# A change to a kernel

A Trainium2 kernel in raw Bass. Each change is traced through the code before it is run; then its result is given, and at the end why.

## The inputs

From the reference program:

~~~python
kernel_name = 'mk_hybrid_d1_jaxref_r8_b95f43'
~~~

The reference program's inputs, by name, type and shape:

~~~text
L0_attn_a_x: float32 [16, 256, 128]
L0_attn_a_Wq: float32 [128, 128]
L0_attn_a_Wk: float32 [128, 128]
L0_attn_a_Wv: float32 [128, 128]
L0_attn_a_Wbeta: float32 [64, 128]
L0_attn_a_bbeta: float32 [64]
L0_attn_a_Wmix: float32 [64, 128]
L0_attn_a_bmix: float32 [64]
L0_attn_a_Wout: float32 [128, 128]
L0_attn_a_bout: float32 [128]
L0_attn_a_ln_g: float32 [128]
L0_attn_a_ln_b: float32 [128]
L0_attn_b_Wq: float32 [128, 128]
L0_attn_b_bq: float32 [128]
L0_attn_b_Wk: float32 [128, 8]
L0_attn_b_bk: float32 [8]
L0_attn_b_Wv: float32 [128, 8]
L0_attn_b_bv: float32 [8]
L0_attn_b_Wo: float32 [128, 128]
L0_attn_b_bo: float32 [128]
L0_ffn_Wg: float32 [8, 128, 512]
L0_ffn_Wu: float32 [8, 128, 512]
L0_ffn_Wd: float32 [8, 512, 128]
~~~

## The kernel

This version passes the check below. Parts that the changes do not touch are left out, as marked.

~~~python
from collections import namedtuple
from contextlib import ExitStack
import numpy as np
import concourse.bass as bass
from concourse import mybir
F32 = mybir.dt.float32
F32R = mybir.dt.float32r
BF16 = mybir.dt.bfloat16
ALU = mybir.AluOpType
ACT = mybir.ActivationFunctionType
AX = mybir.AxisListType
P = 128
# ... lines 13 to 15 left out
NT = NSEQ * SEQ // TOK
# ... lines 17 to 83 left out
class Tile:
    def __init__(self, n, p):
        self.n, self.p = n, p
    def __add__(self, k):
        return Tile(self.n + k, (self.p + k) % 2)
    def real(self):
        return not isinstance(self.n, int) or 0 <= self.n < NT
def after(eng, sem, n):
    if not (isinstance(n, int) and n <= 0):
        eng.wait_ge(sem, n)
def run_steps(eng, step):
    for n in (-1, 0, 1):
        step(Tile(n, n % 2))
    with eng.Fori(1, NT // 2 - 1) as i:
        step(Tile(2 * i, 0))
        step(Tile(2 * i + 1, 1))
    for n in (NT - 2, NT - 1, NT):
        step(Tile(n, n % 2))
def program(nc, a_x, a_Wq, a_Wk, a_Wv, a_Wbeta, a_bbeta, a_Wmix, a_bmix, a_Wout, a_bout, a_ln_g, a_ln_b,
            b_Wq, b_bq, b_Wk, b_bk, b_Wv, b_bv, b_Wo, b_bo, f_Wg, f_Wu, f_Wd, consts, out):
    ctx = ExitStack()
    with ctx:
# ... lines 106 to 143 left out
        XN = sb("XN", [P, 2, SUB, C])
# ... lines 145 to 227 left out
        ld = sems("ld", "x0 x1 x tables_a tables_b wa wb ba bb")
# ... lines 229 to 233 left out
        A = sems("a", "u_k u_q ex_k ex_q re_k re_q phi_k phi_q clip scaled beta scan prod0 prod1 num den dp rc wgt rep "
                      "rs ay y z zsum st2 mv2 ve2 rstd2 zn zg zb done")
# ... lines 236 to 239 left out
        n_a, n_b = norm_of(0), norm_of(2)
# ... lines 241 to 243 left out
        B = sems("b", "u_q u_k hi lo v_ready v_used st_ready st_used kst_ready kst_used row_ready row_used nmh nml "
                      "q2_ready q2_used t_ready t_used pl vhi pv os turn oc ro o ot otc out done")
        FSEMS = "wload0 wload1 wh wl gate up sil mul hh hl d acc ys back done zero"
# ... lines 247 to 262 left out
        def pairs(eng, step, n=NT):
            step(Tile(0, 0))
            step(Tile(1, 1))
            with eng.Fori(1, n // 2) as i:
                step(Tile(2 * i, 0))
                step(Tile(2 * i + 1, 1))
        def quads(eng, step, n=NT):
            for k in range(4):
                step(Tile(k, k % 2))
            with eng.Fori(2, n // 2) as i:
                step(Tile(2 * i, 0))
                step(Tile(2 * i + 1, 1))
        def norm_stats(v, s, t):
            n = s.base + t.n
            after(v, s.mv, SUB * (n - 1))
            for i in range(SUB):
                v.bn_stats(ST[:, t.p, i, :], X[:, t.n, i, :]).then_inc(s.st, 1)
            after(v, s.st, SUB * (n + 1))
            after(v, s.ve, n - 1)
            after(v, s.xn, SUB * (n - 1))
            carry(v)
            for i in range(SUB):
                v.bn_aggr(MV[:, t.p, i, :], ST[:, t.p, i, :]).then_inc(s.mv, 1)
        def norm_rstd(g, s, t):
            n = s.base + t.n
            after(g, s.mv, SUB * (n + 1))
            after(g, s.rstd, n - 1)
            carry(g)
            g.tensor_scalar(VE[:, t.p, :], MV[:, t.p, :, 1], LN_EPS, None, ALU.add).then_inc(s.ve, 1)
            after(g, s.ve, n + 1)
            after(g, s.xn, SUB * (n - 1))
            g.tensor_tensor(RSTD[:, t.p, :], VE[:, t.p, :], HALF[:, :], ALU.pow).then_inc(s.rstd, 1)
        def norm_apply(v, s, t, dst=XN):
            n = s.base + t.n
            after(v, s.rstd, n + 1)
            after(v, s.tp, n - 1)
            for i in range(SUB):
                v.tensor_scalar(dst[:, t.p, i, :], X[:, t.n, i, :], MV[:, t.p, i, 0:1], RSTD[:, t.p, i:i + 1],
                                ALU.subtract, ALU.mult).then_inc(s.xn, 1)
# ... lines 302 to 308 left out
        def meanwhile(t, stage, tiles):
            if isinstance(t.n, int) and t.n == NT:
                for n in tiles:
                    stage(Tile(n, n % 2))
        def first_norm_dve(v, t):
            nxt, old = t + 1, t + -1
            if nxt.real():
                v.wait_ge(A.done, nxt.n + 1)
                norm_stats(v, f[0], nxt)
            if t.real():
                norm_apply(v, f[0], t, XF)
# ... lines 320 to 324 left out
        def early_stats(v, t):
            n = NT + t.n
            v.wait_ge(B.done, SPT * (t.n + 1))
# ... lines 328 to 351 left out
        LAST = Tile(NT - 1, (NT - 1) % 2)
        def early_tile(t, b, k):
            if isinstance(t.n, int) and (t.n, b) == (NT, SPT - 1) and 0 <= k - PV_LAG < NT - 1:
                return Tile(k - PV_LAG, (k - PV_LAG) % 2)
# ... lines 356 to 373 left out
        def live(t, b, back):
            return not isinstance(t.n, int) or 0 <= t.n * SPT + b - back < NSEQ
# ... lines 376 to 381 left out
        ffn_starts = ((A.done, NT), (B.done, NSEQ))
# ... lines 383 to 399 left out
        def _(sp):
            for i, w in enumerate((a_Wq, a_Wk, a_Wv, a_Wbeta, a_Wmix, a_Wout)):
                sp.dma_start(WRAW[0:w.shape[0], i, :], w).then_inc(ld.wa, 16)
            sp.dma_start(CST[:, 0:CB], consts[:, 0:CB]).then_inc(ld.tables_a, 16)
            sp.dma_start(X[:, 0, :, :], x_tok[:, 0]).then_inc(ld.x0, 16)
            row = lambda v: v.rearrange("(a n) -> a n", a=1)
            sp.dma_start(BAH[:, 0, :], a_bbeta.rearrange("(h m) -> h m", m=MA)).then_inc(ld.ba, 16)
            sp.dma_start(BAH[:, 1, :], a_bmix.rearrange("(h m) -> h m", m=MA)).then_inc(ld.ba, 16)
            sp.dma_start(BROW[:, 0:C], row(a_bout)).then_inc(ld.ba, 16)
            sp.dma_start(GB[:, 0, :], row(a_ln_g).broadcast_to([P, C])).then_inc(ld.ba, 16)
            sp.dma_start(GB[:, 1, :], row(a_ln_b).broadcast_to([P, C])).then_inc(ld.ba, 16)
            for n in range(1, NT):
                sp.dma_start(X[:, n, :, :], x_tok[:, n]).then_inc(ld.x1 if n == 1 else ld.x, 16)
            sp.dma_start(CST[:, CB:], consts[:, CB:]).then_inc(ld.tables_b, 16)
            sp.dma_start(BROW[:, C:2 * C], row(b_bo)).then_inc(ld.bb, 16)
            sp.dma_start(BROW[:, 2 * C:], row(b_bv)).then_inc(ld.bb, 16)
            sp.dma_start(WOB[:, :], b_Wo).then_inc(ld.bb, 16)
# ... lines 417 to 421 left out
            sp.dma_start(WQB[:, :], b_Wq).then_inc(ld.wb, 16)
            sp.dma_start(WKB[:, :], b_Wk).then_inc(ld.wb, 16)
            sp.dma_start(WVB[:, :], b_Wv).then_inc(ld.wb, 16)
            sp.dma_start(BRAW[:, 0:C], row(b_bq)).then_inc(ld.wb, 16)
            sp.dma_start(BRAW[:, C:], row(b_bk)).then_inc(ld.wb, 16)
# ... lines 427 to 434 left out
            for n in range(NT):
                sp.wait_ge(f[1].done, n + 1)
# ... lines 437 to 456 left out
        def _(g):
            g.memset(ONES[:, :], 1.0).then_inc(pr.ones, 1)
            g.memset(HALF[:, :], -0.5).then_inc(pr.ones, 1)
            def leave(old):
# ... lines 461 to 465 left out
                g.tensor_tensor(X[:, old.n, :, :], X[:, old.n, :, :], ZN[:, :, :], ALU.add).then_inc(A.done, 1)
            def step(t):
                nxt, old = t + 1, t + -1
                if nxt.real():
                    norm_rstd(g, n_a, nxt)
# ... lines 471 to 476 left out
                        after(g, A.phi_k if name == "k" else A.phi_q, t.n)
                        g.tensor_tensor(U[:, k, :], R1[:, k, :], R2[:, k, :],
                                        ALU.add).then_inc(A.u_k if name == "k" else A.u_q, 1)
                    after(g, a_used["b0"], t.n + 1)
                    after(g, a_used["b1"], t.n + 1)
                    carry(g)
                    g.tensor_scalar(TB[:, :, :], TB[:, :, :], 2 * BMAX - 1, 2 * BMIN - 1,
                                    ALU.min, ALU.max).then_inc(A.clip, 1)
                    after(g, A.clip, t.n + 1)
                    after(g, A.scan, 2 * 5 * t.n)
                    carry(g)
                    g.tensor_scalar(BETA[:, :, :], TB[:, :, :], 0.5, 0.5, ALU.mult, ALU.add).then_inc(A.scaled, 1)
                    after(g, A.scaled, t.n + 1)
                    carry(g)
                    g.memset(BETA[:, :, 0::SEQ], 0.0).then_inc(A.beta, 1)
                older = t + -2
                if older.real():
                    leave(older)
                if not t.real() and t.n == NT:
                    split_lo(g, f[0], 0, 0)
                if old.real():
                    after(g, A.ay, 2 * (old.n + 1))
                    after(g, A.z, old.n - 1)
                    g.tensor_tensor(Y[:, old.p, :], AY[:, 0, :], AY[:, 1, :], ALU.add).then_inc(A.y, 1)
                meanwhile(t, first_rstd, (3,))
                if t.real():
                    after(g, A.scan, 2 * 5 * (t.n + 1))
                    after(g, A.phi_q, t.n + 1)
                    g.tensor_tensor(S[:, 1, :, :], S[:, 1, :, :], spread(PQ[:, t.p, :], 5),
                                    ALU.mult).then_inc(A.prod1, 1)
                if old.real():
                    after(g, A.mv2, SUB * (old.n + 1))
                    after(g, A.rstd2, old.n)
                    carry(g)
                    g.tensor_scalar(VE2[:, :], MV2[:, :, 1], LN_EPS, None, ALU.add).then_inc(A.ve2, 1)
                    after(g, A.ve2, old.n + 1)
                    after(g, A.zn, SUB * old.n)
                    g.tensor_tensor(RSTD2[:, :], VE2[:, :], HALF[:, :], ALU.pow).then_inc(A.rstd2, 1)
                meanwhile(t, first_rstd, (4, 5))
            def first_rstd(t):
                norm_rstd(g, f[0], t)
            g.wait_ge(ld.ba, 80)
            run_steps(g, step)
            leave(LAST)
            for n in (6, 7):
                first_rstd(Tile(n, n % 2))
            ffn_pool(g, 0)
            g.wait_ge(ld.wb, 80)
            hd = lambda k: WB[:, k, :].rearrange("p (h d) -> p h d", d=DB)
            wq = WQB[:, :].rearrange("p (h d) -> p h d", d=DB)
            half = DB // 2
            g.tensor_copy(WB[:, 0, :], WQB[:, :]).then_inc(pr.wb, 1)
            g.tensor_copy(hd(1)[:, :, 0:half], wq[:, :, half:DB]).then_inc(pr.wb, 1)
            g.tensor_copy(hd(1)[:, :, half:DB], wq[:, :, 0:half]).then_inc(pr.wb, 1)
            g.tensor_copy(hd(2), spread(WKB[:, :], HB)).then_inc(pr.wb, 1)
            g.tensor_copy(hd(3)[:, :, 0:half], spread(WKB[:, half:DB], HB)).then_inc(pr.wb, 1)
            g.tensor_copy(hd(3)[:, :, half:DB], spread(WKB[:, 0:half], HB)).then_inc(pr.wb, 1)
            g.wait_ge(pr.wb, 6)
            g.tensor_copy(WBH[:, :, :], WB[:, :, :]).then_inc(pr.wb, 1)
            g.tensor_copy(WVH[:, :], WVB[:, :]).then_inc(pr.wb, 1)
            g.wait_ge(pr.wb, 8)
            g.tensor_tensor(WBL[:, :, :], WB[:, :, :], WBH[:, :, :].bitcast(F32), ALU.subtract).then_inc(pr.wb, 1)
            g.tensor_tensor(WVL[:, :], WVB[:, :], WVH[:, :].bitcast(F32), ALU.subtract).then_inc(pr.wb, 1)
            g.wait_ge(ld.tables_b, 16)
            for j in range(NJ):
                g.tensor_copy(SELR[:, j, :], cst(f"qhi_{j}")).then_inc(pr.selr, 1)
                g.tensor_copy(SELR[:, NJ + j, :], cst(f"qlo_{j}")).then_inc(pr.selr, 1)
            for k, name in enumerate(("khi", "klo", "kone", "ident")):
                g.tensor_copy(SELR[:, 2 * NJ + k, :], cst(name)).then_inc(pr.selr, 1)
            for k, name in enumerate(("mask_rows", "mask_cols", "ident")):
                g.tensor_copy(MASKB[:, k, :], cst(name)).then_inc(pr.selr, 1)
            g.tensor_copy(ONESR[:, 0:P], ONES[0:1, :]).then_inc(pr.selr, 1)
            for k in range(1, SUB):
                g.tensor_copy(ONESR[:, k * P:(k + 1) * P], ONES[0:1, :]).then_inc(pr.selr, 1)
            g.wait_ge(ld.bb, 48)
            br = lambda k: BQKR[:, k, :].rearrange("p (h d) -> p h d", d=DB)
            bq = BRAW[:, 0:C].rearrange("p (h d) -> p h d", d=DB)
            g.tensor_copy(BQKR[:, 0, :], BRAW[:, 0:C]).then_inc(pr.bqkr, 1)
            g.tensor_copy(br(1)[:, :, 0:half], bq[:, :, half:DB]).then_inc(pr.bqkr, 1)
            g.tensor_copy(br(1)[:, :, half:DB], bq[:, :, 0:half]).then_inc(pr.bqkr, 1)
            g.tensor_copy(br(2), spread(BRAW[:, C:], HB)).then_inc(pr.bqkr, 1)
            g.tensor_copy(br(3)[:, :, 0:half], spread(BRAW[:, C + half:], HB)).then_inc(pr.bqkr, 1)
            g.tensor_copy(br(3)[:, :, half:DB], spread(BRAW[:, C:C + half], HB)).then_inc(pr.bqkr, 1)
            g.wait_ge(f[0].done, NT)
            def slot(t, b):
                nxt = t + 1
                for k in range(UNITS):
                    unit = unit_at(t, b, k, T_LAG)
                    if unit:
                        o, _, _, u = unit
                        q = UNITS * o + u
                        after(g, B.t_used, 2 * (q + 1))
                        after(g, B.pv, q - RING + 1)
                        g.tensor_tensor(PL[:, u % RING, :], PT[:, u % RING, :], PH[:, u % RING, :].bitcast(F32),
                                        ALU.subtract).then_inc(B.pl, 1)
                    if (t + 2).real() and (b, k) == (1, 11):
                        norm_rstd(g, n_b, t + 2)
                    if (t + -2).real() and (b, k) == (0, 5):
                        early_rstd(g, t + -2)
                    if isinstance(t.n, int) and (t.n, b, k) == (NT, 1, 4):
                        g.wait_ge(B.pv, UNITS * NSEQ)
                        split_lo(g, f[1], 0, 0)
                    if nxt.real() and (b, k) in ((0, 9), (1, 1)):
                        i, name = (0, "q") if b == 0 else (1, "k")
                        after(g, b_used[name], nxt.n + 1)
                        after(g, b_used[name + "s"], nxt.n + 1)
                        after(g, B.hi, 2 * nxt.n)
                        after(g, B.lo, 2 * nxt.n)
                        g.tensor_tensor(QK[:, i, :], B1[:, i, :], B2[:, i, :],
                                        ALU.add).then_inc(B.u_q if i == 0 else B.u_k, 1)
            norm_rstd(g, n_b, Tile(0, 0))
            run_slots(g, slot)
            ffn_pool(g, 1)
        def ffn_act(act, i):
            s = f[i]
            act.wait_ge(*ffn_starts[i])
            if i == 1:
                norm_hi(act, s, LAST, bank[6 + LAST.p], XTH[:, LAST.n, :])
            act.sem_inc(s.sil, 2)
            def hi(m, k):
                act.wait_ge(s.mul, m * FC + k + 3)
                act.activation(HH[:, k, :], HF[:, k, :], ACT.Copy).then_inc(s.hh, 1)
            def tile(m):
                for k in range(FC):
                    act.wait_ge(s.gate, m * FC + k + 1)
                    act.wait_ge(s.mul, m * FC + k + 1)
                    act.activation(SG[:, k % 2, :], bank[k % 2], ACT.Silu).then_inc(s.sil, 1)
                    if k >= 1:
                        hi(m, k - 1)
                hi(m, FC - 1)
            with act.Fori(0, (NE - 1) * NT // 2) as h:
                tile(2 * h)
                tile(2 * h + 1)
            def stage(t):
                after(act, s.acc, 2 + NT * (NE - 1) + t.n + 1)
                after(act, s.back, t.n - 1)
                act.activation(YS[:, t.p, :], YACC[:, t.n, :], ACT.Copy).then_inc(s.ys, 1)
            def last(t):
                tile((NE - 1) * NT + t.n)
                if (t + -1).real():
                    stage(t + -1)
            quads(act, last)
            stage(LAST)
        @block.scalar
        def _(act):
            for k in range(6):
                w = P if k in (0, 1, 2, 5) else HA * MA
                act.wait_ge(pr.wt, k + 1)
                act.activation(WT[:, k, 0:w], bank[k][:, 0:w], ACT.Copy).then_inc(pr.wtc, 1)
            act.wait_ge(pr.ba, 1)
            act.activation(BA[:, :, :], bank[6][:, 0:2 * MA].rearrange("p (a m) -> p a m", a=2), ACT.Copy,
                           scale=0.5).then_inc(pr.ba, 1)
            def step(t):
                nxt, old = t + 1, t + -1
                if t.real():
                    for k, name in enumerate("kq"):
                        u, ex, re, phi = ((A.u_k, A.ex_k, A.re_k, A.phi_k), (A.u_q, A.ex_q, A.re_q, A.phi_q))[k]
                        act.wait_ge(u, t.n + 1)
                        after(act, phi, t.n)
                        act.activation(EX[:, k, :], U[:, k, :], ACT.Exp).then_inc(ex, 1)
                        act.wait_ge(ex, t.n + 1)
                        act.activation(U[:, k, :], U[:, k, :], ACT.Relu).then_inc(re, 1)
                    for m in range(MA):
                        act.wait_ge(a_ready[f"b{m}"], t.n + 1)
                        after(act, A.scaled, t.n)
                        act.activation(TB[:, m, :], bank[PBANK[f"b{m}"]], ACT.Tanh, bias=BA[:, 0, m:m + 1],
                                       scale=0.5).then_inc(a_used[f"b{m}"], 1)
                    act.wait_ge(a_ready["mx"], t.n + 1)
                    after(act, A.wgt, t.n - 1)
                    act.activation(MIX[:, t.p, :], bank[PBANK["mx"]][:, 0:SEQ], ACT.Tanh, bias=BMIXD[:, 1:2],
                                   scale=0.5).then_inc(a_used["mx"], 1)
                meanwhile(t, lambda w: first_hi(act, f[0], w.n), (0,))
                meanwhile(t, first_norm, (0, 1))
                meanwhile(t, lambda w: first_hi(act, f[0], w.n), (1,))
                if old.real():
                    for m in range(MA):
                        act.wait_ge(A.rep, 2 * old.n + m + 1)
                        after(act, A.ay, 2 * old.n)
                        act.activation(RS[:, m, :], bank[7], ACT.Copy).then_inc(A.rs, 1)
                meanwhile(t, first_norm, range(2, NT))
                if nxt.real():
                    after(act, a_ready["v3"], nxt.n - 1)
                    norm_hi(act, n_a, nxt, bank[0], XH[:, nxt.p, :])
            def first_norm(t):
                norm_hi(act, f[0], t, bank[t.p], XTH[:, t.n, :])
            act.wait_ge(pr.bmix, 2)
            run_steps(act, step)
            ffn_act(act, 0)
            def prepare(nxt, b, k):
                if (b, k) == (0, 4):
                    after(act, B.v_ready, nxt.n - 1)
                    norm_hi(act, n_b, nxt, bank[6], XH[:, nxt.p, :])
                if (b, k) in ((1, 0), (1, 4)):
                    i = k // 4
# ... lines 671 to 683 left out
            def slot(t, b):
                nxt = t + 1
                n = t.n * SPT + b
                for k in range(UNITS):
# ... lines 688 to 706 left out
                    if isinstance(t.n, int) and (t.n, b, k) == (NT, 1, 3):
# ... lines 708 to 730 left out
            act.wait_ge(f[0].done, NT)
# ... lines 732 to 735 left out
        def ffn_pe(pe, i):
# ... lines 737 to 767 left out
            def back(t):
                after(pe, s.ys, t.n + 1)
                after(pe, s.done, t.n - 1)
# ... lines 771 to 789 left out
            def last(t):
                tile((NE - 1) * NT + t.n, t.n, 1, t.p, 0 if isinstance(t.n, int) and t.n == 0 else 1)
# ... lines 792 to 799 left out
        def _(pe):
            pe.wait_ge(ld.tables_a, 16)
            pe.wait_ge(ld.wa, 96)
# ... lines 803 to 850 left out
            def step(t):
                nxt, old = t + 1, t + -1
                if t.real():
                    pe.wait_ge(n_a.lo, t.n + 1)
# ... lines 855 to 879 left out
                if nxt.real():
                    after(pe, n_a.lo, nxt.n)
                    norm_turn(pe, n_a, nxt, bank[0])
            pe.wait_ge(ld.ba, 80)
# ... lines 884 to 944 left out
            def turn_sums(o, ob, a, more):
                if a == 0:
                    pe.wait_ge(B.os, 2 * (o + 1))
                    after(pe, B.done, o)
# ... lines 949 to 979 left out
            def project_b(nxt, i):
                pe.wait_ge(n_b.lo, n_b.base + nxt.n + 1)
# ... lines 982 to 1007 left out
            def slot(t, b):
# ... lines 1009 to 1011 left out
                for k in range(UNITS):
# ... lines 1013 to 1022 left out
                    if k == T_LAG - 1 and has1:
# ... lines 1024 to 1029 left out
                        after(pe, B.done, n - 2)
                        stack2(n - 1, op, 1 - b, 1)
                    if nxt.real():
                        if k == 3 and has1:
                            pe.wait_ge(B.q2_used, 2 * n - 1)
                        if (b, k) == (0, 3):
                            if t.real():
                                pe.wait_ge(B.kst_used, t.n + 1)
                            norm_turn(pe, n_b, nxt, bank[6])
# ... lines 1039 to 1043 left out
                            query_stack(nxt, k - 5)
                        if (b, k) == (1, 10):
                            key_stack(nxt)
                    early = early_tile(t, b, k)
                    if early:
                        pe.wait_ge(B.row_used, UNITS * NSEQ)
                        after(pe, f[1].lo, f[1].base + early.n - 1 if early.n >= 2 else 0)
                        early_turn(pe, early, bank[early.p])
                    unit = unit_at(t, b, k, PV_LAG)
                    if unit:
                        values(*unit)
                    if has2:
                        if k == OUT_STEP:
                            turn_sums(n - 2, b, 0, has1)
                        if k == OUT_STEP + 1:
                            turn_sums(n - 2, b, 1, has1)
                        if k == OUT_STEP + 3:
                            turn_out(n - 2, b)
                        if k == OUT_STEP + 5:
                            project_out(n - 2, b)
            pe.wait_ge(f[0].done, NT)
            pe.wait_ge(pr.bqkr, 6)
            for k in range(4):
                m = pe.matmul(bank[7][:, k:k + 1], BQKR[0:1, k, :], ONES[0:1, 0:1], start=True, stop=True)
            m.then_inc(pr.bqk, 1)
            pe.wait_ge(pr.bqk, 2)
            pe.wait_ge(pr.selr, 2 * NJ + 4 + 3 + SUB)
            pe.wait_ge(pr.wb, 10)
            pe.wait_ge(pr.zero, 6)
            run_slots(pe, slot)
            ffn_pe(pe, 1)
        def ffn_dve(v, i):
            s = f[i]
            v.wait_ge(*ffn_starts[i])
            if i == 1:
                early_stats(v, LAST)
                early_apply(v, LAST)
                norm_lo(v, s, LAST, bank[6 + LAST.p], XTH[:, LAST.n, :], XTL[:, LAST.n, :])
            v.sem_inc(s.mul, 2)
            v.sem_inc(s.acc, 2)
            v.wait_ge(s.zero, 1)
            def mul(m, k):
                v.wait_ge(s.up, m * FC + k + 1)
                v.wait_ge(s.sil, m * FC + k + 3)
                v.wait_ge(s.d, m * FC + k + 1)
                v.tensor_tensor(HF[:, k, :], SG[:, k % 2, :], bank[2 + k % 2], ALU.mult).then_inc(s.mul, 1)
            def lo(m, k):
                v.wait_ge(s.hh, m * FC + k + 1)
                v.tensor_tensor(HL[:, k, :], HF[:, k, :], HH[:, k, :].bitcast(F32), ALU.subtract).then_inc(s.hl, 1)
            def add(m, t, p):
                v.wait_ge(s.d, (m + 2) * FC)
                v.tensor_tensor(YACC[:, t, :], YACC[:, t, :], bank[4 + p], ALU.add).then_inc(s.acc, 1)
            def tile(m, p, before):
                mul(m, 0)
                mul(m, 1)
                lo(m, 0)
                if before is not None:
                    add(m - 1, before, 1 - p)
                mul(m, 2)
                lo(m, 1)
                mul(m, 3)
                lo(m, 2)
                lo(m, 3)
            def residual(t):
                after(v, s.back, t.n + 1)
                v.tensor_tensor(X[:, t.n, :, :], X[:, t.n, :, :], by_sub(bank[6 + t.p]), ALU.add).then_inc(s.done, 1)
            def expert(e, u, before):
                first = (2 * e + u) * NT
                tile(first, 0, before)
                tile(first + 1, 1, 0)
                with v.Fori(1, NT // 2) as h:
                    tile(first + 2 * h, 0, 2 * h - 1)
                    tile(first + 2 * h + 1, 1, 2 * h)
            expert(0, 0, None)
            expert(0, 1, NT - 1)
            with v.Fori(1, NE // 2 - 1) as e:
                expert(e, 0, NT - 1)
                expert(e, 1, NT - 1)
            expert(NE // 2 - 1, 0, NT - 1)
            def last(t):
# ... lines 1124 to 1138 stand in the diff
            hd = lambda k: WT[:, k, :].rearrange("p (h d) -> p d h", d=DA)
            dh = lambda k: LA[:, k, :].rearrange("p (d h) -> p d h", d=DA)
            for k, w in ((0, 1), (2, 0)):
                v.tensor_copy(dh(k), hd(w)).then_inc(pr.la, 1)
                v.tensor_copy(dh(k + 1)[:, 0:2, :], hd(w)[:, 2:4, :]).then_inc(pr.la, 1)
                v.tensor_copy(dh(k + 1)[:, 2:4, :], hd(w)[:, 0:2, :]).then_inc(pr.la, 1)
            for c in range(DA):
                v.tensor_copy(dh(4 + c), spread(hd(2)[:, c, :], DA)).then_inc(pr.la, 1)
            for m in range(MA):
                hm = WT[:, 3, 0:HA * MA].rearrange("p (h m) -> p m h", m=MA)
                v.tensor_copy(dh(8 + m), spread(hm[:, m, :], DA)).then_inc(pr.la, 1)
            hm = WT[:, 4, 0:HA * MA].rearrange("p (h m) -> p m h", m=MA)
            for b in range(SPT):
                dst = LA[:, 10 + b, :].rearrange("p (b m h) -> p b m h", b=SPT, m=MA)
                for m in range(MA):
                    v.tensor_tensor(dst[:, b, m, :], hm[:, m, :], hm[:, 1 - m, :], ALU.subtract).then_inc(pr.la, 1)
            v.wait_ge(pr.la, 17)
            v.tensor_copy(LAH[:, :, :], LA[:, :, :]).then_inc(pr.la, 1)
            v.wait_ge(pr.la, 18)
            v.tensor_tensor(LAL[:, :, :], LA[:, :, :], LAH[:, :, :].bitcast(F32), ALU.subtract).then_inc(pr.la, 1)
            v.tensor_scalar(WOUT[:, :], WT[:, 5, :], 0.5, None, ALU.mult).then_inc(pr.wout, 1)
            v.wait_ge(pr.ba, 2)
            v.tensor_tensor(BMIXD[:, 0:1], BA[:, 1, 0:1], BA[:, 1, 1:2], ALU.subtract).then_inc(pr.bmix, 1)
            v.wait_ge(pr.bmix, 1)
            v.tensor_scalar(BMIXD[:, 1:2], BMIXD[:, 0:1], cst("sign"), None, ALU.mult).then_inc(pr.bmix, 1)
            def rope_part(t, k, name, table, dst):
                v.wait_ge(a_ready[name], t.n + 1)
                after(v, (A.u_k, A.u_q)[k], t.n)
                v.tensor_tensor(seqs(dst), seqs(bank[PBANK[name]]), spread(cst(table), SPT),
                                ALU.mult).then_inc(a_used[name], 1)
            def phi(t, k):
                v.wait_ge((A.re_k, A.re_q)[k], t.n + 1)
                if k == 0:
                    after(v, A.scan, 10 * t.n)
                else:
                    after(v, A.prod0, t.n - 1)
                    after(v, A.prod1, t.n - 1)
                v.scalar_tensor_tensor(KV[:, 4, :] if k == 0 else PQ[:, t.p, :], EX[:, k, :], 1.0, U[:, k, :],
                                       ALU.min, ALU.add).then_inc((A.phi_k, A.phi_q)[k], 1)
            def weighted(old, m):
                v.wait_ge(A.rs, 2 * old.n + m + 1)
# ... lines 1180 to 1191 stand in the diff
                v.wait_ge(A.rstd2, t.n + 1)
                after(v, A.done, t.n)
                for k in range(SUB):
                    v.tensor_scalar(ZN[:, k, :], Z[:, k, :], MV2[:, k, 0:1], RSTD2[:, k:k + 1], ALU.subtract,
                                    ALU.mult).then_inc(A.zn, 1)
            def scans(t, m):
                v.wait_ge(A.beta, t.n + 1)
                v.wait_ge(a_used["v3"], t.n + 1)
                after(v, A.den, t.n)
                after(v, A.num, 2 * (t.n - 1) + m + 1)
                for c in range(5):
                    v.tensor_tensor_scan(S[:, m, c, :], BETA[:, m, :], KV[:, c, :], 0.0, ALU.mult,
                                         ALU.add).then_inc(A.scan, 1)
            def step(t):
                nxt, old = t + 1, t + -1
                if t.real():
                    rope_part(t, 0, "k", "cos_a", R1[:, 0, :])
                    rope_part(t, 0, "ks", "sin_a", R2[:, 0, :])
                    rope_part(t, 1, "q", "cos_a", R1[:, 1, :])
                    rope_part(t, 1, "qs", "sin_a", R2[:, 1, :])
                if (t + -2).real():
                    normalise_z(t + -2)
                meanwhile(t, first_norm, (-1, 0, 1))
                if old.real():
                    v.wait_ge(A.den, old.n + 1)
                    v.tensor_scalar(DP[:, :], bank[4][:, 0:SEQ], DEN_EPS, None, ALU.add).then_inc(A.dp, 1)
                    v.wait_ge(A.dp, old.n + 1)
                    v.reciprocal(RC[:, :], DP[:, :]).then_inc(A.rc, 1)
                    v.wait_ge(A.rc, old.n + 1)
                    v.wait_ge(a_used["mx"], old.n + 1)
                    v.scalar_tensor_tensor(WGT[:, :], MIX[:, old.p, :], 1.0, RC[:, :], ALU.add,
                                           ALU.mult).then_inc(A.wgt, 1)
                if t.real():
                    phi(t, 0)
                    phi(t, 1)
                for c in range(DA):
                    if t.real():
                        v.wait_ge(A.phi_k, t.n + 1)
                        v.wait_ge(a_ready[f"v{c}"], t.n + 1)
                        v.tensor_tensor(KV[:, c, :], KV[:, 4, :], bank[PBANK[f"v{c}"]],
                                        ALU.mult).then_inc(a_used[f"v{c}"], 1)
                if old.real():
                    weighted(old, 0)
                if t.real():
                    scans(t, 0)
                if old.real():
                    weighted(old, 1)
                meanwhile(t, first_norm, (2,))
                if t.real():
                    v.wait_ge(A.scan, 10 * t.n + 5)
                    v.wait_ge(A.phi_q, t.n + 1)
                    v.tensor_tensor(S[:, 0, :, :], S[:, 0, :, :], spread(PQ[:, t.p, :], 5),
                                    ALU.mult).then_inc(A.prod0, 1)
                    scans(t, 1)
                if old.real():
                    v.wait_ge(A.z, old.n + 1)
                    after(v, A.zn, SUB * old.n)
                    v.tensor_tensor(Z[:, :, :], XN[:, old.p, :, :], by_sub(bank[4]), ALU.add).then_inc(A.zsum, 1)
                    v.wait_ge(A.zsum, old.n + 1)
                    after(v, A.mv2, SUB * old.n)
                    for k in range(SUB):
                        v.bn_stats(ST2[:, k, :], Z[:, k, :]).then_inc(A.st2, 1)
                    v.wait_ge(A.st2, SUB * (old.n + 1))
                    carry(v)
                    for k in range(SUB):
                        v.bn_aggr(MV2[:, k, :], ST2[:, k, :]).then_inc(A.mv2, 1)
                meanwhile(t, first_norm, (3, 4))
                if nxt.real():
                    after(v, A.zsum, nxt.n - 1)
                    norm_apply(v, n_a, nxt)
                if (t + 2).real():
                    stats_a(t + 2)
                if nxt.real():
# ... lines 1265 to 1271 stand in the diff
                first_norm(Tile(n, n % 2))
            ffn_dve(v, 0)
            def maximum(t, b, k):
                n = t.n * SPT + b
                after(v, B.nml, 2 * (n - 1))
                v.wait_ge(B.row_ready, UNITS * n + k + 1)
                if k < NG:
                    dst, src = NM[:, b, 0, NJ * k:NJ * (k + 1)], r3(bank[k % 2], NJ)
                else:
                    h = 2 * (k - NG)
                    dst, src = NM[:, b, 1, h:h + 2], r3(bank[k % 2], 2)
                v.tensor_reduce(dst, src, AX.X, ALU.max, negate=True).then_inc(B.row_used, 1)
            def split_maxima(t, b):
                n = t.n * SPT + b
                v.wait_ge(B.row_used, UNITS * (n + 1))
                after(v, B.q2_ready, 2 * (n - 1))
                dst = lambda a, r: NMP[:, b, a, :, :].rearrange("p j (g r) -> p g j r", g=NG)[:, :, :, r]
                src = lambda a: NM[:, b, a, :].rearrange("p (g j) -> p g j", g=NG)
                for a in range(2):
                    v.tensor_copy(dst(a, 3 * DB), src(a)).then_inc(B.nmh, 1)
                v.wait_ge(B.nmh, 2 * (n + 1))
                for a in range(2):
                    v.tensor_tensor(dst(a, 3 * DB + 1), src(a), dst(a, 3 * DB).bitcast(F32),
                                    ALU.subtract).then_inc(B.nml, 1)
            def gather_sums(o, a):
                v.wait_ge(B.turn, 2 * o + a + 1)
                acc = bank[7].rearrange("p (j g r) -> p g j r", j=NJ, g=NG)
                after(v, B.o, o)
                ro = RO[:, a, :].rearrange("p (g j) -> p g j", g=NG)
                v.reciprocal(ro, acc[:, :, :, DB]).then_inc(B.ro, 1)
                v.wait_ge(B.ro, 2 * o + a + 1)
                ro = bass.AP(ro.tensor, ro.offset, [*ro.ap, [0, DB]])
                for i in range(2):
                    at = i * (DB + 1)
                    v.tensor_tensor(OC[:, i, a, :, :, :], acc[:, :, :, at:at + DB], ro, ALU.mult).then_inc(B.oc, 1)
            def normalise(o, ob):
                v.wait_ge(B.oc, 4 * (o + 1))
                after(v, B.ot, o - 1)
                oc = lambda i: OC[:, i, :, :, :, :].rearrange("p a g j c -> p (a g j c)")
                v.tensor_tensor(OB[:, ob, :, :].rearrange("p a c -> p (a c)"), oc(0), oc(1), ALU.add).then_inc(B.o, 1)
            def residual_b(n, t_n, b):
                v.wait_ge(B.out, n + 1)
                xs = X[:, t_n, 2 * b:2 * b + 2, :]
                v.tensor_tensor(xs, xs, bank[7][:, 0:2 * C].rearrange("p (a c) -> p a c", a=2),
                                ALU.add).then_inc(B.done, 1)
            def rope_b(t, k, name, table, dst, bias):
                v.wait_ge(b_ready[name], t.n + 1)
                after(v, (B.u_q, B.u_k)[k], t.n)
                v.scalar_tensor_tensor(seqs(dst), seqs(bank[6]), bias, spread(cst(table), SPT), ALU.add,
                                       ALU.mult).then_inc(b_used[name], 1)
            def split_b(nxt, i):
                v.wait_ge(B.hi, 2 * nxt.n + i + 1)
                after(v, B.kst_ready, nxt.n)
                v.tensor_tensor(QKL[:, i, :], QK[:, i, :], QKH[:, i, :].bitcast(F32), ALU.subtract).then_inc(B.lo, 1)
            def split_v(nxt):
                src = bank[6][:, 0:SUB * DB].rearrange("p (s c) -> p s c", s=SUB)
                part = lambda c: VS[:, nxt.p, :, VAT + c:VAT + c + DB]
                v.wait_ge(B.v_ready, nxt.n + 1)
                after(v, B.pv, 2 * UNITS * (nxt.n - 1))
                v.tensor_copy(part(0), src).then_inc(B.vhi, 1)
                v.wait_ge(B.vhi, nxt.n + 1)
                v.tensor_tensor(part(DB + 1), src, part(0).bitcast(F32),
                                ALU.subtract).then_inc(B.v_used, 1)
            def slot(t, b):
                nxt = t + 1
                n = t.n * SPT + b
                for k in range(UNITS):
                    if nxt.real():
                        if (b, k) == (0, 6):
                            rope_b(nxt, 0, "q", "cos_b", B1[:, 0, :], BQK[:, 0:1])
                        if (b, k) == (0, 8):
                            rope_b(nxt, 0, "qs", "sin_b", B2[:, 0, :], BQK[:, 1:2])
                        if (b, k) == (0, 10):
                            rope_b(nxt, 1, "k", "cos_b", B1[:, 1, :], BQK[:, 2:3])
                        if (b, k) == (1, 0):
                            rope_b(nxt, 1, "ks", "sin_b", B2[:, 1, :], BQK[:, 3:4])
                    if live(t, b, 2):
                        if k in (OUT_STEP + 1, OUT_STEP + 2):
                            gather_sums(n - 2, k - OUT_STEP - 1)
                        if k == OUT_STEP + 2:
                            normalise(n - 2, b)
                        if k == OUT_STEP + 6:
                            residual_b(n - 2, t.n - 1, b)
# ... lines 1355 to 1361 stand in the diff
                            norm_lo(v, n_b, nxt, bank[6], XH[:, nxt.p, :], XL[:, nxt.p, :])
                        if (b, k) == (1, 2):
                            split_b(nxt, 0)
                        if (b, k) == (1, 4):
                            split_v(nxt)
                        if (b, k) == (1, 5):
                            split_b(nxt, 1)
                    if (t + 2).real() and (b, k) == (1, 10):
                        norm_stats(v, n_b, t + 2)
                    early = early_tile(t, b, k)
                    if early:
                        norm_lo(v, f[1], early, bank[early.p], XTH[:, early.n, :], XTL[:, early.n, :])
                    if (t + -2).real() and (b, k) == (0, 3):
                        early_stats(v, t + -2)
                    if (t + -2).real() and (b, k) == (0, 7):
                        early_apply(v, t + -2)
# ... lines 1378 to 1384 stand in the diff
            ffn_dve(v, 1)
_INS = ["L0_attn_a_" + n for n in "x Wq Wk Wv Wbeta bbeta Wmix bmix Wout bout ln_g ln_b".split()] + \
       ["L0_attn_b_" + n for n in "Wq bq Wk bk Wv bv Wo bo".split()] + ["L0_ffn_" + n for n in "Wg Wu Wd".split()]
def kernel(**inputs):
    import numpy as _np
    import concourse.bacc as _bacc
    from concourse import mybir as _mybir
    from concourse.bass_utils import run_bass_kernel_spmd as _run
    nc = _bacc.Bacc("TRN2", target_bir_lowering=False, num_devices=1)
    arrays, args = {}, []
    for name in _INS:
        a = _np.ascontiguousarray(inputs[name])
        arrays[f"in_{name}_dram"] = a
        args.append(nc.dram_tensor(f"in_{name}_dram", a.shape, _mybir.dt.from_np(a.dtype), kind="ExternalInput").ap())
    tables = _np.concatenate(list(_C.values()), axis=1)
    arrays["in_tables_dram"] = tables
    args.append(nc.dram_tensor("in_tables_dram", tables.shape, _mybir.dt.float32, kind="ExternalInput").ap())
    shape = inputs["L0_attn_a_x"].shape
    args.append(nc.dram_tensor("out_0_dram", shape, _mybir.dt.float32, kind="ExternalOutput").ap())
    program(nc, *args)
    r = _run(nc, [arrays], core_ids=[0])
    return r.results[0]["out_0_dram"]
~~~

## The check

Each version is built for the chip and then run in the instruction-level simulator with its race detector on. The run must end, and the outputs must be finite and agree with the reference within bounds. A version can fail by a data race, a semaphore race, a deadlock, NaN or inf, wrong values, a read of memory that it has not written, or a refusal by the build. The simulator fills memory that was never written with NaN and refuses most reads of bytes that still belong to an earlier tile.

## Change 1, to the kernel above

~~~diff
--- before.py
+++ after.py
@@ -1124,15 +1124,27 @@
                 tile((NE - 1) * NT + t.n, t.p, NT - 1 if isinstance(t.n, int) and t.n == 0 else t.n - 1)
                 if (t + -2).real():
                     residual(t + -2)
+                if i == 0 and isinstance(t.n, int) and t.n == 3:
+                    v.wait_ge(s.done, 1)
+                    norm_stats(v, n_b, Tile(0, 0))
             quads(v, last)
+            if i == 0:
+                norm_apply(v, n_b, Tile(0, 0))
             add(NE * NT - 1, NT - 1, 1)
             residual(LAST + -1)
             residual(LAST)
         @block.vector
         def _(v):
+            def stats_a(t):
+                if isinstance(t.n, int) and t.n < 2:
+                    v.wait_ge((ld.x0, ld.x1)[t.n], 16)
+                else:
+                    v.wait_ge(ld.x, 16 * (NT - 2))
+                norm_stats(v, n_a, t)
             v.wait_ge(ld.wa, 96)
             v.tensor_copy(LA[:, 0, :].rearrange("p (c h) -> p c h", c=DA),
                           WRAW[:, 5, :].rearrange("p (h c) -> p c h", c=DA)).then_inc(pr.wout, 1)
+            stats_a(Tile(0, 0))
             v.wait_ge(pr.wtc, 6)
             v.memset(LA[:, 10:12, :], 0.0).then_inc(pr.la, 1)
             v.wait_ge(pr.la, 1)
@@ -1180,12 +1192,6 @@
                 v.wait_ge(A.num, 2 * old.n + m + 1)
                 after(v, A.y, old.n)
                 v.tensor_tensor(AY[:, m, :], RS[:, m, :], bank[5 + m], ALU.mult).then_inc(A.ay, 1)
-            def stats_a(t):
-                if isinstance(t.n, int) and t.n < 2:
-                    v.wait_ge((ld.x0, ld.x1)[t.n], 16)
-                else:
-                    v.wait_ge(ld.x, 16 * (NT - 2))
-                norm_stats(v, n_a, t)
             def first_norm(t):
                 first_norm_dve(v, t)
             def normalise_z(t):
@@ -1265,7 +1271,6 @@
                     after(v, a_ready["v3"], nxt.n - 1)
                     norm_lo(v, n_a, nxt, bank[0], XH[:, nxt.p, :], XL[:, nxt.p, :])
             v.wait_ge(pr.ones, 2)
-            stats_a(Tile(0, 0))
             run_steps(v, step)
             normalise_z(LAST)
             for n in range(5, NT + 1):
@@ -1355,7 +1360,7 @@
                     if t.real():
                         maximum(t, b, k)
                     if nxt.real():
-                        if (b, k) == (0, 0):
+                        if (b, k) == (0, 0) and t.real():
                             norm_apply(v, n_b, nxt)
                         if (b, k) == (0, 4):
                             after(v, B.v_ready, nxt.n - 1)
@@ -1378,7 +1383,6 @@
                 if t.real():
                     split_maxima(t, b)
             v.wait_ge(f[0].done, NT)
-            norm_stats(v, n_b, Tile(0, 0))
             v.wait_ge(pr.zero, 6)
             v.wait_ge(pr.bqk, 2)
             run_slots(v, slot)
~~~

### Trace

1. The hunks in order.
 - `ffn_dve.last`: for `i == 0`, static `t.n == 3`, adds `v.wait_ge(s.done, 1)` and `norm_stats(v, n_b, Tile(0, 0))` (X[:,0], ST[:,0], MV[:,0], semaphores st, mv).
 - After `quads(v, last)`: for `i == 0`, adds `norm_apply(v, n_b, Tile(0, 0))` (waits rstd, tp; writes XN[:,0]; increments xn), ahead of the last `add` and two `residual`s.
 - Vector block: `stats_a` is defined earlier, and `stats_a(Tile(0, 0))` runs after the first WOUT copy instead of after `pr.ones`; the old definition and call go.
 - `slot`: the (0,0) `norm_apply(v, n_b, nxt)` now needs `t.real()`.
 - The old `norm_stats(v, n_b, Tile(0, 0))` after `v.wait_ge(f[0].done, NT)` goes.

2. Early `stats_a(Tile(0, 0))`: are its inputs ready? It waits `ld.x0 >= 16`; that DMA is the only printed increment of x0 and fills X[:,0]. In `norm_stats`, n = base + 0; if n_a's base is 0, the waits at n-1 are skipped, and bn_aggr follows `after(v, s.st, SUB)`. Only HALF and ONES depend on `pr.ones`, and bn_stats reads neither. The SP queue issues x0 without waiting on Vector. `carry` is not printed. Both uses of `stats_a` come after its new definition. No fault shows.

3. `norm_stats` for n_b at t.n == 3: does the condition trigger once, with X[:,0] final? `quads` calls step with ints 0 to 3, then loop values that are not ints, so once. `last(2)` issued `residual(0)`, last(3) issued `residual(1)`. `residual(0)` increments done to 1 and is the last printed write of X[:,0] in this FFN. The new wait at 1 therefore orders the read after that write, which matters because the Trainium skill says the DRAIN does not make same-engine read-after-write safe. Can that wait hang? `residual(0)` needs back >= 1, which follows ys from `stage(0)` on Scalar, issued in Scalar's `last(1)`; no part of it needs a later Vector instruction than those already issued. Closed.

4. The ring: MV[:,0] and ST[:,0] are reused. `after(v, s.xn, SUB * (n - 1))` and `after(v, s.ve, n - 1)` guard the previous users of MV at that parity, and `after(v, s.mv, SUB * (n - 1))` the previous user of ST. The f[0] norm is complete before the FFN body runs its experts, so these counts hold provided the bases follow one another; `norm_of` is left out.

5. `norm_apply(v, n_b, Tile(0, 0))` opens with `after(v, s.rstd, n + 1)`. Who gives that increment? Only `norm_rstd` on Pool: `g.tensor_tensor(RSTD...).then_inc(s.rstd, 1)`. The Pool code for n_b tile 0 is `norm_rstd(g, n_b, Tile(0, 0))`, printed just before `run_slots(g, slot)`. The other n_b call is `norm_rstd(g, n_b, t + 2)` inside `slot`, later still.

6. What stands ahead of it on Pool? After `ffn_pool(g, 0)` and the weight copies comes `g.wait_ge(f[0].done, NT)`. The diff does not touch it. So Pool computes the n_b tile 0 rstd only once f[0].done is NT.

7. Who brings f[0].done to NT? `residual(t)` increments it by 1 on Vector. Inside `quads`, `last(t)` runs `residual(t-2)` for t = 2 .. NT-1, which is tiles 0 .. NT-3: NT-2 increments. The other two are `residual(LAST + -1)` and `residual(LAST)`, both after the new `norm_apply` in Vector's program order. The Vector queue is strict FIFO by the Trainium skill (its PSUM page), and a wait holds what stands behind it. At the new wait, done can therefore reach NT-2 only.

8. Could rstd already be at n + 1 from some other norm? If the semaphore is shared with earlier norms, n + 1 is base + 1, one past their counts; if separate, it needs 1. In either case `norm_rstd` itself uses the same n, with `after(g, s.rstd, n - 1)`, and tile 0 is its n-th update. `ffn_pool` is left out, but an n_b tile 0 update there would be a second one beside the printed call, since that call is unchanged; and in the passing code its input stats did not exist until Vector had passed `f[0].done >= NT`. No printed line gives the increment earlier.

9. The cycle: Vector waits rstd from Pool; Pool waits done = NT; done needs Vector's two residuals behind the wait. It holds on every schedule. Scalar and PE cannot break it, as neither increments rstd or done in printed lines.

10. Remaining hunk: `and t.real()` drops only the t = -1 apply, the one for tile 0, which matches the moved call in count. The removed `norm_stats` likewise has one replacement. No second fault.

11. Forecast: the early stats are ordered, but the early `norm_apply` sits ahead of the residuals that Pool's `g.wait_ge(f[0].done, NT)` requires before its rstd. The run should stop in a deadlock near the end of the first FFN, ahead of any wrong output.

Verdict before the run: it deadlocks (chance of passing: 3 in 100).

### Result

The version deadlocked.

~~~text
DeadlockException: Deadlock detected!
simulate(): machine quiescent with 5 timeline(s) still parked — deadlock:
  Core 0: DVE waits for PL, PL waits for DVE.
  The program has branches, so an instruction said to be still to come may never run.
  Core 0: DVE is stuck at I-13397 (EventSemaphore, just before kernel.py:300): norm_rstd (Sem179) is 16 and must be >= 17. PL I-654 (TensorTensor, kernel.py:294) would add 1, but comes 4 instructions after I-649, where PL is stuck; 5 more instructions would add to it.
  Core 0: PL is stuck at I-649 (EventSemaphore, just before kernel.py:291): f0_done (Sem236) is 6 and must be >= 8. DVE I-13405 (TensorTensor, kernel.py:1109) would add 1, but comes 6 instructions after I-13397, where DVE is stuck; 1 more instruction would add to it.
  Core 0: ACT is stuck at I-2061 (EventSemaphore, just before kernel.py:613): f0_acc (Sem233) is 65 and must be >= 66. DVE I-13403 (TensorTensor, kernel.py:1095) would add 1, but comes 5 instructions after I-13397, where DVE is stuck.
  Core 0: PE is stuck at I-6502 (EventSemaphore, just before kernel.py:772): f0_ys (Sem234) is 7 and must be >= 8. ACT I-2062 (Activation, kernel.py:613) would add 1, but comes 1 instruction after I-2061, where ACT is stuck.
  Core 0: SP is stuck at I-142 (EventSemaphore, just before kernel.py:387): f1_wl (Sem241) is 0 and must be >= 1. PL I-1508 (TensorTensor, kernel.py:397) would add 1, but comes 428 instructions after I-649, where PL is stuck; 3 more instructions would add to it.
~~~

## Trying a fix

Step 9 found this cycle: DVE needs norm_rstd 17 and has 16; PL needs f0_done 8 and has 6, with I-13405 behind I-13397. Tile 0's Pool `norm_rstd` must precede `g.wait_ge(f[0].done, NT)`; moving it keeps the early apply, and its statistics are already issued.

~~~diff
--- before.py
+++ after.py
@@ -558,4 +558,5 @@
             g.tensor_copy(br(3)[:, :, 0:half], spread(BRAW[:, C + half:], HB)).then_inc(pr.bqkr, 1)
             g.tensor_copy(br(3)[:, :, half:DB], spread(BRAW[:, C:C + half], HB)).then_inc(pr.bqkr, 1)
+            norm_rstd(g, n_b, Tile(0, 0))
             g.wait_ge(f[0].done, NT)
             def slot(t, b):
@@ -585,5 +586,4 @@
                         g.tensor_tensor(QK[:, i, :], B1[:, i, :], B2[:, i, :],
                                         ALU.add).then_inc(B.u_q if i == 0 else B.u_k, 1)
-            norm_rstd(g, n_b, Tile(0, 0))
             run_slots(g, slot)
             ffn_pool(g, 1)
~~~

Pool reached I-649 past all its weight copies, so the moved `norm_rstd` needs only the early statistics, through its `s.mv` wait. Vector then gets 17 and issues both residuals. Its VE and RSTD guards use counts already reached, and Pool keeps the wait on `f[0].done` before its slots. The remaining risk is an ordering in left-out code, such as `carry` or the turn of tile 0, that relied on the later apply. Chance of passing: 86 in 100.

The patched version passed the check.

By the printed waits Pool's rstd for tile 0 needs the early statistics, and the pass bears out that it does not need all of `f[0].done`. The repair cures the fault, adds no wait and gives up no part of the change; `g.wait_ge(f[0].done, NT)` still stands ahead of Pool's slots. The patched version was not run on a chip. The earlier `stats_a` hunk ran only together with the others, so it is not proven alone.

## Why change 1 failed

The deciding rule comes from the code and the message: a wait never passes when the increment it lacks lies behind another wait that depends on it. The Trainium skill's hang page lists unsatisfiable semaphore waits as a cause of hangs, so a chip would hang too; not run.

Before the change the same Pool order was harmless, because Vector issued both last residuals ahead of anything that waited for this rstd.

The trace in hindsight. The forecast before the run was right, and steps 5 to 7 and 9 decided it. With NT = 8, the NT-2 of step 7 is the count in the message.

Step 8 is false in "tile 0 is its n-th update": with n = 16 it is update n + 1, the 17th. The conclusion stands. The message also settles that step's doubt: the semaphore is shared, and no left-out `ffn_pool` line had supplied the increment.

Step 4 rested on the left-out `norm_of`, and step 10's count on the left-out `run_slots`. The patched version keeps the early stats and the guarded `norm_apply` of steps 2, 3 and 10 unchanged and passes, so no second fault shows there.

To carry over. When a consumer's work is moved ahead of a phase's last increments, find the producer of every semaphore it waits on, and check whether that producer, directly or through other engines, sits behind a wait for those very increments.
